# A change to a kernel

A Trainium2 kernel in raw Bass. Each change is traced through the code before it is run; then its result is given, and at the end why.

## The inputs

From the reference program:

~~~python
kernel_name = 'mk_rec_standalone_d1_rec_r8_3a41ec'
~~~

The reference program's inputs, by name, type and shape:

~~~text
r_x: float32 [512, 32, 128]
r_noise: float32 [512, 32, 8]
L0_rec_ln1_w: float32 [128]
L0_rec_ln1_b: float32 [128]
L0_rec_ln2_w: float32 [128]
L0_rec_ln2_b: float32 [128]
L0_rec_Wq: float32 [4, 128, 32]
L0_rec_Wk: float32 [4, 128, 32]
L0_rec_Wv: float32 [4, 128, 32]
L0_rec_Wo: float32 [128, 128]
L0_rec_bo: float32 [128]
L0_rec_Wr: float32 [128, 8]
L0_rec_br: float32 [8]
L0_rec_Wn: float32 [128, 8]
L0_rec_bn: float32 [8]
L0_rec_Wsk: float32 [128, 1]
L0_rec_bsk: float32 [1]
L0_rec_W1: float32 [8, 128, 512]
L0_rec_b1: float32 [8, 512]
L0_rec_W2: float32 [8, 512, 128]
L0_rec_b2: float32 [8, 128]
~~~

## The kernel

This version passes the check below. Parts that the changes do not touch are left out, as marked.

~~~python
from contextlib import ExitStack
import concourse.bass as bass
from concourse import mybir
ALU = mybir.AluOpType
ACT = mybir.ActivationFunctionType
AX = mybir.AxisListType
F32 = mybir.dt.float32
F32R = mybir.dt.float32r
BF16 = mybir.dt.bfloat16
U32 = mybir.dt.uint32
P = 128
EPS = 1e-5
NEG = -1e30
def wait(eng, sem, value):
    if not (isinstance(value, int) and value <= 0):
        eng.wait_ge(sem, value)
def build(nc, x, noise, ln1_w, ln1_b, ln2_w, ln2_b, Wq, Wk, Wv, Wo, bo, Wr, br, Wn, bn, Wsk, bsk,
          W1, b1, W2, b2, out):
    B, T, C = x.shape
    H, _, HS = Wq.shape
    E, _, HF = W1.shape
    K = 2
    N = B * T
    J = 4
    G = J * P
    NG = N // G
    NB = P // T
    CH = HF // P
    MG = K * N // G + E
    ER = N + G
    RW = 132
    LW = 96
    NL = 2 * E + 1
    FAR = 1 << 24
    BLANKS = 5
    SCALE = float(C) ** -0.5
    assert C == P and HS == 32 and T == 32 and H * HS == C and NG % 4 == 0 and MG % 4 == 0
    xt = x.rearrange("b t c -> (b t) c").rearrange("(n p) c -> p n c", p=P)
    noise_t = noise.rearrange("b t e -> (b t) e").rearrange("(n p) e -> p n e", p=P)
    out_t = out.rearrange("b t c -> (b t) c").rearrange("(n p) c -> p n c", p=P)
    rows = nc.dram_tensor("expert_rows", [E * ER + BLANKS * G, RW], F32, kind="Internal").ap()
    results = nc.dram_tensor("expert_results", [K * N, C], F32, kind="Internal").ap()
    results_t = results.rearrange("(k n p) c -> p k n c", k=K, p=P)
    wsplit1 = nc.dram_tensor("split_weights1", [E * P, 2 * HF + CH], F32, kind="Internal").ap()
    wsplit2 = nc.dram_tensor("split_weights2", [E * P, 2 * HF + 1], F32, kind="Internal").ap()
    ctx = ExitStack()
    with ctx:
        def sb(name, shape, dt=F32):
            return ctx.enter_context(nc.sbuf_tensor(name, shape, dt))
        def sem(name):
            return ctx.enter_context(nc.semaphore(name))
        ident = sb("ident", [P, P])
        before = sb("before", [P, P], BF16)
        ones = sb("ones", [P, P], BF16)
        zeros = sb("zeros", [P, P])
        causal = sb("causal", [P, T])
        in_batch = sb("in_batch", [P, NB, T])
        expert_no = sb("expert_no", [P, E])
        wq = sb("wq", [C, H, HS])
        wk = sb("wk", [C, H, HS])
        wv = sb("wv", [C, H, HS])
        wo = sb("wo", [C, C])
        wrouter = sb("wrouter", [C, LW])
        brouter = sb("brouter", [P, NL])
        wq_parts = sb("wq_parts", [C, 2, C], F32R)
        wk_parts = sb("wk_parts", [C, 2, C], F32R)
        bo_rest = sb("bo_rest", [3, 3, C])
        bo_part = sb("bo_part", [3, 3, C], BF16)
        bo_own = sb("bo_own", [3, C])
        bo_rows = sb("bo_rows", [3, J, C], BF16)
        norm1 = sb("norm1", [C, 2])
        norm2 = sb("norm2", [C, 2])
        one = sb("one", [P, 1])
        xres = sb("xres", [P, N // P, C])
        noise_sb = sb("noise_sb", [P, N // P, E])
        gates = sb("gates", [P, N // P, K])
        keep = sb("keep", [P, N // P])
        gdiff = sb("gdiff", [P, N // P])
        gexp = sb("gexp", [P, N // P])
        gden = sb("gden", [P, N // P])
        gfirst = sb("gfirst", [P, N // P])
        gsecond = sb("gsecond", [P, N // P])
        fill = sb("fill", [P, E])
        stats = sb("stats", [P, 2, J, 6])
        moments = sb("moments", [P, 2, J, 2])
        var_eps = sb("var_eps", [P, 2, J])
        log_var = sb("log_var", [P, 2, J])
        rstd0 = sb("rstd0", [P, 2, J])
        newt_a = sb("newt_a", [P, 2, J])
        newt_b = sb("newt_b", [P, 2, J])
        rstd = sb("rstd", [P, 2, J])
        shift = sb("shift", [P, 2, J])
        z1 = sb("z1", [P, 2, J, C])
        z2 = sb("z2", [P, 2, J, C])
        hT = sb("hT", [C, G])
        qT = sb("qT", [C, G])
        kT = sb("kT", [C, G])
        v_sb = sb("v_sb", [P, 2, J, C])
        sc = sb("sc", [P, H, J, T])
        sc_m = sb("sc_m", [P, H, J, T])
        smax = sb("smax", [P, H, J])
        probs = sb("probs", [P, H, J, T])
        psum_row = sb("psum_row", [P, H, J])
        prec = sb("prec", [P, H, J])
        pn = sb("pn", [P, H, J, T])
        pT = sb("pT", [P, 2, H, J, T])
        oT = sb("oT", [C, J, NB, T])
        nT = sb("nT", [C, G])
        logit = sb("logit", [P, J, NL])
        nabs = sb("nabs", [P, J, E])
        nexp = sb("nexp", [P, J, E])
        nlog = sb("nlog", [P, J, E])
        spl = sb("spl", [P, J, E])
        nsp = sb("nsp", [P, J, E])
        noisy = sb("noisy", [P, J, E])
        top = sb("top", [P, J, 8])
        top_i = sb("top_i", [P, J, 8], U32)
        top_f = sb("top_f", [P, K, J])
        far = sb("far", [P, J])
        row_sum = sb("row_sum", [P, K * J])
        hot = sb("hot", [P, K, J, E])
        hot_any = sb("hot_any", [P, J, E], BF16)
        rowno = sb("rowno", [P, J, E])
        rowhot = sb("rowhot", [P, K * J, E])
        rows_of = sb("rows_of", [P, 2, K * J], U32)
        token = sb("token", [P, K, J])
        pay = sb("pay", [P, 2, K, J, RW])
        blocks_of = sb("blocks_of", [P, E])
        over = sb("over", [P, E, NG])
        steps512 = sb("steps512", [P, NG])
        below = sb("below", [P, E, E])
        ends3 = sb("ends3", [P, E, E])
        ends = sb("ends", [P, E])
        block_no = sb("block_no", [P, MG + 1])
        fours = sb("fours", [P, MG // 4])
        fours_used = sb("fours_used", [P, MG // 4])
        fours_sum = sb("fours_sum", [P, 1])
        blocks_more = sb("blocks_more", [P, 1], U32)
        past = sb("past", [P, MG + 1, E])
        jump = sb("jump", [P, E])
        past_jump = sb("past_jump", [P, MG + 1, E])
        exp_f = sb("exp_f", [P, MG + 1])
        weights_at = sb("weights_at", [P, MG + 1], U32)
# ... lines 144 to 170 left out
        ps = ctx.enter_context(nc.psum_tensor("ps", [P, 8, 512], F32))
# ... lines 172 to 196 left out
        s_z1T_made = sem("z1T_made")
        s_hT_made = sem("hT_made")
        s_hT_hi = sem("hT_hi")
        s_hT_lo = sem("hT_lo")
        s_qk_parts = sem("qk_parts")
        s_bo_split = sem("bo_split")
        s_q_made = sem("q_made")
        s_q_copied = sem("q_copied")
        s_k_made = sem("k_made")
        s_k_copied = sem("k_copied")
        s_v_made = sem("v_made")
        s_v_copied = sem("v_copied")
        s_s_made = sem("s_made")
        s_s_masked = sem("s_masked")
        s_s_max = sem("s_max")
        s_s_less = sem("s_less")
        s_exp_made = sem("exp_made")
        s_p_sum = sem("p_sum")
        s_p_inv = sem("p_inv")
        s_p_norm = sem("p_norm")
        s_pT_made = sem("pT_made")
        s_o_made = sem("o_made")
        s_oT_made = sem("oT_made")
        s_wo_made = sem("wo_made")
        s_x1_made = sem("x1_made")
        s_z2T_made = sem("z2T_made")
        s_nT_made = sem("nT_made")
        s_logits_made = sem("logits_made")
        s_route = sem("route")
        s_noise_exp = sem("noise_exp")
        s_noise_log = sem("noise_log")
        s_rank_made = sem("rank_made")
        s_pay_word = sem("pay_word")
        s_token_next = sem("token_next")
        s_pay_made = sem("pay_made")
        s_word_made = sem("word_made")
        s_sent0 = sem("sent0")
        s_sent1 = sem("sent1")
        s_table = sem("table")
        s_gate_exp = sem("gate_exp")
        s_gate = sem("gate")
        s_pads_out = sem("pads_out")
        s_zeros_set = sem("zeros_set")
        s_results_zeroed = sem("results_zeroed")
        s_e_in0 = sem("e_in0")
        s_e_in1 = sem("e_in1")
        s_e_in2 = sem("e_in2")
        s_e_in3 = sem("e_in3")
        s_w1_in0 = sem("w1_in0")
        s_w1_in1 = sem("w1_in1")
        s_w1_in2 = sem("w1_in2")
        s_w1_in3 = sem("w1_in3")
        s_w2_in0 = sem("w2_in0")
        s_w2_in1 = sem("w2_in1")
        s_w2_in2 = sem("w2_in2")
        s_w2_in3 = sem("w2_in3")
        s_words_kept = sem("words_kept")
        s_xgT_made = sem("xgT_made")
        s_x32_made = sem("x32_made")
        s_x_hi = sem("x_hi")
        s_x_lo = sem("x_lo")
        s_h_made = sem("h_made")
        s_h32_made = sem("h32_made")
        s_h_hi = sem("h_hi")
        s_h_lo = sem("h_lo")
        s_y_part = sem("y_part")
        s_yT_made = sem("yT_made")
        s_yrow_made = sem("yrow_made")
        s_yrow_copied = sem("yrow_copied")
        s_res_out0 = sem("res_out0")
        s_res_out1 = sem("res_out1")
        s_res_out2 = sem("res_out2")
        s_res_out3 = sem("res_out3")
        s_f_in0 = sem("f_in0")
        s_f_in1 = sem("f_in1")
        s_f_in2 = sem("f_in2")
        s_f_in3 = sem("f_in3")
        s_f_half = sem("f_half")
        s_f_made = sem("f_made")
        s_f_out0 = sem("f_out0")
        s_f_out1 = sem("f_out1")
        x_in, sent = [s_x_in0, s_x_in1], [s_sent0, s_sent1]
        w1_in, w2_in = [s_w1_in0, s_w1_in1, s_w1_in2, s_w1_in3], [s_w2_in0, s_w2_in1, s_w2_in2, s_w2_in3]
        e_in = [s_e_in0, s_e_in1, s_e_in2, s_e_in3]
        res_out = [s_res_out0, s_res_out1, s_res_out2, s_res_out3]
        f_in, f_out = [s_f_in0, s_f_in1, s_f_in2, s_f_in3], [s_f_out0, s_f_out1]
        Y_BANKS = (4, 7)
        NORM = 7
        ROUTE = 18
        SENT = 16 * K * J
        CONSTS = 16 * 11
        BO_SPLIT = 9
        TABLE = 17
        pay_u = pay[:].bitcast(U32)
        blank_u = blank[:].bitcast(U32)
        def pair(n, par, per):
            if isinstance(n, int):
                return (n // 2) * per
            return n * (per // 2) - par * (per // 2)
        def quad(n, slot, per):
            if isinstance(n, int):
                return (n // 4) * per
            return n * (per // 4) - slot * (per // 4)
        def blocks(eng, body):
            eng.wait_ge(s_table, TABLE)
            used = eng.value_load(blocks_more[0:1, 0:1], min_val=0, max_val=MG - 4) + 4
            for i in range(4):
                body(i, i)
            with eng.Fori(4, MG - 3, 4) as i:
                with eng.If(i < used):
                    for d in range(4):
                        body(i + d, d)
            return used
        def tiles(a, n):
            return a[:, bass.ds(n * J, J), :]
        def tile(a, n, j):
            return a[:, bass.ds(n * J + j, 1), :]
        def pipeline(eng, step):
            for t in range(-2, 5):
                step(t, t % 2)
            with eng.Fori(5, NG - 4, 2) as t:
                step(t, 1)
                step(t + 1, 0)
            for t in range(NG - 3, NG + 3):
                step(t, t % 2)
        def apart(eng, *waits):
            known = [(q, v if isinstance(v, int) else eng.to_reg(v)) for q, v in waits]
            if not all(isinstance(v, int) for _, v in known):
                eng.wait_ge(s_pool_consts, 1)
            for q, v in known:
                wait(eng, q, v)
        def live(n):
            return not isinstance(n, int) or 0 <= n < NG
        def has(i):
            return not isinstance(i, int) or i >= 0
        def upto(n):
            return min(n, NG) if isinstance(n, int) else n
        block = ctx.enter_context(nc.Block())
        @block.sync
        def _(sp):
            def load_x(n, par):
                apart(sp, (s_z1, n - 1))
                sp.dma_start(tiles(xres, n), xt[:, bass.ds(n * J, J), :]).then_inc(x_in[par], 16)
            def zero_results(n):
                sp.dma_start(results[bass.ds(n * K * G, K * G), :].rearrange("(p r) c -> p r c", p=P),
                             zeros[:].unsqueeze(1).to_broadcast([P, K * J, C])).then_inc(s_results_zeroed, 16)
            load_x(0, 0)
            load_x(1, 1)
            sp.dma_start(norm1[:, 0:1], ln1_w.unsqueeze(1)).then_inc(s_consts_in, 16)
            sp.dma_start(norm1[:, 1:2], ln1_b.unsqueeze(1)).then_inc(s_consts_in, 16)
            sp.dma_start(norm2[:, 0:1], ln2_w.unsqueeze(1)).then_inc(s_consts_in, 16)
            sp.dma_start(norm2[:, 1:2], ln2_b.unsqueeze(1)).then_inc(s_consts_in, 16)
            sp.dma_start(wq[:], Wq.rearrange("h c s -> c h s")).then_inc(s_consts_in, 16)
            sp.dma_start(wk[:], Wk.rearrange("h c s -> c h s")).then_inc(s_consts_in, 16)
            sp.dma_start(wv[:], Wv.rearrange("h c s -> c h s")).then_inc(s_consts_in, 16)
            sp.dma_start(wo[:], Wo).then_inc(s_consts_in, 16)
            sp.wait_ge(s_router_zeroed, 1)
            sp.dma_start(wrouter[:, 0:E], Wr).then_inc(s_consts_in, 16)
            sp.dma_start(wrouter[:, E:2 * E], Wn).then_inc(s_consts_in, 16)
            sp.dma_start(wrouter[:, 2 * E:NL], Wsk).then_inc(s_consts_in, 16)
            sp.dma_start(bo_rest[:, 0], bo.partition_broadcast(3)).then_inc(s_biases_in, 16)
            sp.dma_start(brouter[:, 0:E], br.partition_broadcast(P)).then_inc(s_biases_in, 16)
            sp.dma_start(brouter[:, E:2 * E], bn.partition_broadcast(P)).then_inc(s_biases_in, 16)
            sp.dma_start(brouter[:, 2 * E:NL], bsk.partition_broadcast(P)).then_inc(s_biases_in, 16)
            sp.dma_start(noise_sb[:], noise_t).then_inc(s_noise_in, 16)
            sp.wait_ge(s_zeros_set, 1)
            with sp.Fori(2, NG - 1, 2) as n:
                load_x(n, 0)
                zero_results(n)
                load_x(n + 1, 1)
                zero_results(n + 1)
            zero_results(0)
            zero_results(1)
            with nc.allow_non_contiguous_dma(reason="a few KB of biases"):
                for e in range(E):
                    sp.dma_start(bias_t[:, e, 0:CH], b1[e].rearrange("(k p) -> p k", p=P)).then_inc(s_biases_in, 16)
                    sp.dma_start(bias_t[:, e, CH:CH + 1], b2[e].unsqueeze(1)).then_inc(s_biases_in, 16)
            sp.wait_ge(s_biases_in, 16 * (4 + 2 * E))
            with nc.allow_non_contiguous_dma(reason="a few KB of biases"):
                sp.dma_start(wsplit1.rearrange("(e p) w -> p e w", p=P)[:, :, 2 * HF:],
                             bias_t[:, :, 0:CH]).then_inc(s_bias_out, 16)
                sp.dma_start(wsplit2.rearrange("(e p) w -> p e w", p=P)[:, :, 2 * HF:],
                             bias_t[:, :, CH:CH + 1]).then_inc(s_bias_out, 16)
            sp.wait_ge(s_blank_word, 1)
            for e in range(BLANKS):
                sp.dma_start(rows[E * ER + e * G:E * ER + (e + 1) * G, :].rearrange("(p j) c -> p j c", j=J),
                             blank[:]).then_inc(s_blank_out, 16)
            sp.wait_ge(s_table, TABLE)
            for e in range(E):
                first = sp.value_load(fill_u[0:1, e:e + 1], min_val=0, max_val=E * ER - G)
                sp.dma_start(rows[bass.ds(first, G), :].rearrange("(p j) c -> p j c", j=J),
                             blank[:]).then_inc(s_pads_out, 16)
            sp.wait_ge(s_blank_out, 16 * BLANKS)
            sp.wait_ge(s_pads_out, 16 * E)
            sp.wait_ge(s_bias_out, 32)
            sp.wait_ge(s_cut_out, 32 * E)
            for q in sent:
                sp.wait_ge(q, SENT * NG // 2)
            def load_block(i, slot):
                row = sp.value_load(rows_at[0:1, bass.ds(i, 1)], min_val=0, max_val=E * ER + (BLANKS - 1) * G)
                at = sp.value_load(weights_at[0:1, bass.ds(i, 1)], min_val=0, max_val=(E - 1) * P)
                apart(sp, (s_x32_made, i - 3),
                          (s_words_kept, i - 3))
                sp.dma_start(xg[slot], rows[bass.ds(row, G), :].rearrange("(p j) c -> p j c", j=J)
                             ).then_inc(e_in[slot], 16)
                apart(sp, (s_yT_made, i - 3))
                sp.dma_start(w1x[:, slot].bitcast(F32), wsplit1[bass.ds(at, P), :]).then_inc(w1_in[slot], 16)
                sp.dma_start(w2x[:, slot].bitcast(F32), wsplit2[bass.ds(at, P), :]).then_inc(w2_in[slot], 16)
            load_block(0, 0)
            used = blocks(sp, lambda i, slot: load_block(i + 1, (slot + 1) % 4))
            apart(sp, *[(q, used * (16 * J // 4)) for q in res_out])
            def load_results(n, slot):
                apart(sp, (s_f_made, n - 3))
                for k in range(K):
                    sp.dma_start(yin[slot][:, k], results_t[:, k, bass.ds(n * J, J), :]).then_inc(f_in[slot], 16)
            for n in range(4):
                load_results(n, n)
            with sp.Fori(4, NG - 3, 4) as n:
                for d in range(4):
                    load_results(n + d, d)
        @block.tensor
        def _(pe):
            def transposes(to, of, ready):
                for j in range(J):
                    m = nc.tensor.transpose(to[:, j * P:(j + 1) * P], of[:, j], ident[:])
                m.then_inc(ready, 1)
            def step(t, par):
                odd = 1 - par
                def scores(j):
                    if not live(t):
                        return
                    for b in range(NB):
                        for h in range(H):
                            at = slice(j * P + b * T, j * P + (b + 1) * T)
                            m = nc.tensor.matmul(ps[b * T:(b + 1) * T, h, j * T:(j + 1) * T],
                                                 qT[h * HS:(h + 1) * HS, at], kT[h * HS:(h + 1) * HS, at],
                                                 start=True, stop=True,
                                                 tile_position=(h * HS, b * T))
                    if j == J - 1:
                        m.then_inc(s_s_made, 1)
                def values(j):
                    if not live(t - 1):
                        return
                    for h in range(H):
                        for b in range(NB):
                            m = nc.tensor.matmul(ps[h * HS:(h + 1) * HS, b, P + j * T:P + (j + 1) * T],
                                                 v_sb[b * T:(b + 1) * T, odd, j, h * HS:(h + 1) * HS],
                                                 pT[b * T:(b + 1) * T, odd, h, j, :], start=True, stop=True,
                                                 tile_position=(b * T, h * HS))
                    if j == J - 1:
                        m.then_inc(s_o_made, 1)
                def projection(bank, parts):
                    nc.tensor.matmul(ps[:, bank, :], parts[:, 0], hT_hi, start=True, stop=False)
                    nc.tensor.matmul(ps[:, bank, :], parts[:, 1], hT_hi, start=False, stop=False)
                    return nc.tensor.matmul(ps[:, bank, :], parts[:, 0], hT_lo, start=False, stop=True)
                if live(t):
                    apart(pe, (s_k_copied, t + 1),
                              (s_oT_made, t - 1),
                              (s_s_masked, t))
                scores(0)
                n = t - 3
                if live(n):
                    pe.wait_ge(s_nT_made, n + 1)
                    wait(pe, s_route, n * ROUTE)
                    for j in range(J):
                        m = nc.tensor.matmul(ps[:, 7, j * LW:(j + 1) * LW], nT[:, j * P:(j + 1) * P], wrouter[:],
                                             start=True, stop=True)
                    m.then_inc(s_logits_made, 1)
                n = t + 1
                if live(n):
                    pe.wait_ge(s_z1, n + 1)
                    wait(pe, s_x1_made, n - 2)
                    transposes(ps[:, 4, :], z1[:, odd], s_z1T_made)
                scores(1)
                scores(2)
                if live(n):
                    pe.wait_ge(s_hT_made, n + 1)
                    wait(pe, s_v_copied, n)
                    for j in range(J):
                        m = nc.tensor.matmul(ps[:, 5, j * P:(j + 1) * P], hT[:, j * P:(j + 1) * P],
                                             wv[:].rearrange("c h s -> c (h s)"), start=True, stop=True)
                    m.then_inc(s_v_made, 1)
                scores(3)
                if live(n):
                    pe.wait_ge(s_hT_lo, n + 1)
                    projection(4, wq_parts).then_inc(s_q_made, 1)
                    wait(pe, s_nT_made, n - 3)
                    projection(6, wk_parts).then_inc(s_k_made, 1)
                if live(t - 1):
                    apart(pe, (s_pT_made, t),
                              (s_s_masked, upto(t + 1)))
                values(0)
                values(1)
                n = t - 2
                if live(n):
                    pe.wait_ge(s_z2, n + 1)
                    wait(pe, s_k_copied, upto(n + 4))
                    transposes(ps[:, 6, :], z2[:, par], s_z2T_made)
                values(2)
                values(3)
                n = t - 3
                if live(n):
                    pe.wait_ge(s_route, n * ROUTE + 12)
                    wait(pe, s_route, n * ROUTE)
                    for j in range(J):
                        rank = ps[:, 7, 384 + j * E:384 + (j + 1) * E]
                        nc.tensor.matmul(rank, before[:], hot_any[:, j, :], start=True, stop=(j == 0))
                        for i in range(j):
                            nc.tensor.matmul(rank, ones[:], hot_any[:, i, :], start=False, stop=(i == j - 1))
                    for j in range(J):
                        m = nc.tensor.matmul(ps[:, 7, 416:416 + E], ones[:], hot_any[:, j, :],
                                             start=(j == 0), stop=(j == J - 1))
                    m.then_inc(s_rank_made, 1)
                n = t - 1
                if live(n):
                    pe.wait_ge(s_oT_made, n + 1)
                    wait(pe, s_q_copied, upto(n + 3))
                    nc.tensor.matmul(ps[:, 4, :], ones[0:3, :], bo_rows[:].rearrange("p j c -> p (j c)"),
                                     start=True, stop=False)
                    for j in range(J):
                        m = nc.tensor.matmul(ps[:, 4, j * P:(j + 1) * P], oT[:, j].rearrange("c b t -> c (b t)"),
                                             wo[:], start=False, stop=(j == J - 1))
                    m.then_inc(s_wo_made, 1)
            pe.wait_ge(s_pool_consts, 1)
            pe.wait_ge(s_consts_in, CONSTS)
            pe.wait_ge(s_qk_parts, 4)
            pe.wait_ge(s_bo_split, BO_SPLIT)
            pipeline(nc.tensor, step)
            def rows_in(i, slot):
                pe.wait_ge(e_in[slot], quad(i, slot, 16) + 16)
                wait(pe, s_x32_made, i)
                transposes(ps[:, 5, :], xg[slot][:, :, 0:C], s_xgT_made)
            def rows_out(i):
                wait(pe, s_yT_made, i + 1)
                wait(pe, s_yrow_copied, i)
                transposes(ps[:, 6, :], yT[:].rearrange("c (j p) -> c j p", j=J), s_yrow_made)
            def first_layer(i, slot, c):
                par = slot % 2
                w_hi = w1x[:, slot, c * P:(c + 1) * P]
                w_lo = w1x[:, slot, HF + c * P:HF + (c + 1) * P]
                if c == 0:
                    pe.wait_ge(s_x_lo, i + 1)
                    pe.wait_ge(w1_in[slot], quad(i, slot, 16) + 16)
                wait(pe, s_h_hi, (i - 1) * CH + c + 1)
                nc.tensor.matmul(ps[:, c, :], w_hi, xhi[:, par], start=True, stop=False)
                nc.tensor.matmul(ps[:, c, :], w_hi, xlo[:, par], start=False, stop=False)
                nc.tensor.matmul(ps[:, c, :], w_lo, xhi[:, par], start=False, stop=True).then_inc(s_h_made, 1)
            def second_layer(i, slot, c):
                w_hi = w2x[:, slot, c * P:(c + 1) * P]
                w_lo = w2x[:, slot, HF + c * P:HF + (c + 1) * P]
                if c == 0:
                    pe.wait_ge(w2_in[slot], quad(i, slot, 16) + 16)
                    wait(pe, s_yT_made, i - 1)
                pe.wait_ge(s_h_lo, i * CH + c + 1)
                bank = Y_BANKS[slot % 2]
                nc.tensor.matmul(ps[:, bank, :], w_hi, hhi[:, c], start=(c == 0), stop=False)
                nc.tensor.matmul(ps[:, bank, :], w_lo, hhi[:, c], start=False, stop=False)
                nc.tensor.matmul(ps[:, bank, :], w_hi, hlo[:, c], start=False, stop=(c == CH - 1)).then_inc(s_y_part, 1)
            def experts(i, slot):
                for c in range(CH):
                    if has(i - 1):
                        second_layer(i - 1, (slot - 1) % 4, c)
                    first_layer(i, slot, c)
                    if c == 0 and has(i - 2):
                        rows_out(i - 2)
                    if c == 1:
                        rows_in(i + 1, (slot + 1) % 4)
            pe.wait_ge(s_route, NG * ROUTE)
            pe.wait_ge(s_x1_made, NG)
            pe.wait_ge(s_nT_made, NG)
            rows_in(0, 0)
            used = blocks(nc.tensor, experts)
            for c in range(CH):
                second_layer(used - 1, 3, c)
                if c == 0:
                    rows_out(used - 2)
            rows_out(used - 1)
        @block.scalar
        def _(act):
            def norm_rows(z, which, n):
                for j in range(J):
                    m = nc.scalar.activation(z[:, j:j + 1], tile(xres, n, j), ACT.Identity,
                                             bias=shift[:, which, j:j + 1], scale=rstd[:, which, j:j + 1])
                return m
            def step(t, par):
                odd = 1 - par
                which = slice(0 if live(t + 2) else 1, 2 if live(t - 2) else 1)
                n = t + 1
                if live(n):
# ... lines 586 to 654 left out
            def affine_rows(i):
                act.wait_ge(s_xgT_made, i + 1)
                wait(act, s_x_lo, i)
                nc.scalar.activation(x32[:], ps[:, 5, :], ACT.Identity, bias=norm2[:, 1:2],
                                     scale=norm2[:, 0:1]).then_inc(s_x32_made, 1)
            def experts(i, slot):
                for c in range(CH):
                    act.wait_ge(s_h_made, i * CH + c + 1)
                    wait(act, s_h_lo, i * CH + c - 1)
                    b1_c = w1x[:, slot, 2 * HF + c:2 * HF + c + 1].bitcast(F32)
                    nc.scalar.activation(h32[:, c % 2], ps[:, c, :], ACT.Relu, bias=b1_c).then_inc(s_h32_made, 1)
                    wait(act, s_y_part, (i - 1) * CH + c + 1)
                    nc.scalar.activation(hhi[:, c], ps[:, c, :], ACT.Relu, bias=b1_c).then_inc(s_h_hi, 1)
                    if c == 1:
                        affine_rows(i + 1)
            affine_rows(0)
            blocks(nc.scalar, experts)
            def store(n, par):
                act.wait_ge(s_f_made, n + 1)
                act.dma_start(out_t[:, bass.ds(n * J, J), :], fin[:, par]).then_inc(f_out[par], 16)
# ... lines 675 to 680 left out
        def _(dve):
            ev = nc.vector
            def step(t, par):
                odd = 1 - par
                norms = [(w, n) for w, n in ((1, t - 2), (0, t + 2)) if live(n)]
                which = slice(0 if live(t + 2) else 1, 2 if live(t - 2) else 1)
                base = (t + 2) * NORM
                n = t - 2
# ... lines 689 to 865 left out
            ev.scalar_tensor_tensor(rows_at[:], block_no[:], float(G), row_part[:], ALU.mult,
                                    ALU.add).then_inc(s_table, 1)
            ev.tensor_copy(fill_u[:], fill[:]).then_inc(s_table, 1)
            ev.tensor_tensor(fours_used[:], fours[:], ends[:, E - 1:E].to_broadcast([P, MG // 4]),
                             ALU.is_lt).then_inc(s_table, 1)
            dve.wait_ge(s_table, 14)
            ev.tensor_reduce(fours_sum[:], fours_used[:], AX.X, ALU.add).then_inc(s_table, 1)
            dve.wait_ge(s_table, 15)
            ev.tensor_scalar(fours_sum[:], fours_sum[:], 1.0, 4.0, ALU.max, ALU.mult).then_inc(s_table, 1)
            dve.wait_ge(s_table, 16)
            ev.tensor_scalar(blocks_more[:], fours_sum[:], -4.0, None, ALU.add).then_inc(s_table, 1)
            dve.wait_ge(s_gate_exp, 1)
            ev.tensor_scalar(gden[:], gexp[:], 1.0, None, ALU.add).then_inc(s_gate, 1)
            dve.wait_ge(s_gate, 1)
            ev.reciprocal(gfirst[:], gden[:]).then_inc(s_gate, 1)
            dve.wait_ge(s_gate, 2)
            ev.tensor_tensor(gates[:, :, 0], gfirst[:], keep[:], ALU.mult).then_inc(s_gate, 1)
            ev.tensor_tensor(gsecond[:], gexp[:], gfirst[:], ALU.mult).then_inc(s_gate, 1)
            dve.wait_ge(s_gate, 4)
            ev.tensor_tensor(gates[:, :, 1], gsecond[:], keep[:], ALU.mult).then_inc(s_gate, 1)
            dve.wait_ge(s_gate, 5)
            def split_rows(i, par):
                dve.wait_ge(s_x32_made, i + 1)
                wait(dve, s_h_made, (i - 1) * CH)
                ev.tensor_copy(xhi[:, par], x32[:]).then_inc(s_x_hi, 1)
                dve.wait_ge(s_x_hi, i + 1)
                ev.tensor_tensor(xlo[:, par], x32[:], xhi[:, par].bitcast(F32), ALU.subtract).then_inc(s_x_lo, 1)
            def copy_yT(i, slot):
                dve.wait_ge(s_y_part, (i + 1) * CH)
                wait(dve, s_yrow_made, i)
                ev.tensor_scalar(yT[:], ps[:, Y_BANKS[slot % 2], :], w2x[:, slot, 2 * HF:2 * HF + 1].bitcast(F32), None,
                                 ALU.add).then_inc(s_yT_made, 1)
            def copy_rows(i, slot):
                dve.wait_ge(s_yrow_made, i + 1)
                wait(dve, res_out[slot], quad(i, slot, 16 * J))
                ev.tensor_copy(yrow[slot].rearrange("p j c -> p (j c)"), ps[:, 6, :]).then_inc(s_yrow_copied, 1)
            def keep_words(i, slot):
                dve.wait_ge(e_in[slot], quad(i, slot, 16) + 16)
                wait(dve, res_out[slot], quad(i, slot, 16 * J))
                ev.tensor_copy(words[:, slot], xg[slot][:, :, C].bitcast(U32)).then_inc(s_words_kept, 1)
            def experts(i, slot):
                par = slot % 2
                for c in range(CH):
                    if c == 3 and has(i - 1):
                        copy_yT(i - 1, (slot - 1) % 4)
                    dve.wait_ge(s_h_hi, i * CH + c + 1)
                    wait(dve, s_y_part, (i - 1) * CH + c + 1)
                    ev.tensor_tensor(hlo[:, c], h32[:, c % 2], hhi[:, c].bitcast(F32), ALU.subtract).then_inc(s_h_lo, 1)
                    if c == 0 and has(i - 2):
                        copy_rows(i - 2, (slot - 2) % 4)
                    if c == 1:
                        split_rows(i + 1, 1 - par)
                keep_words(i + 1, (slot + 1) % 4)
            split_rows(0, 0)
            keep_words(0, 0)
            used = blocks(nc.vector, experts)
            copy_rows(used - 2, 2)
            copy_yT(used - 1, 3)
            copy_rows(used - 1, 3)
            def combine(n, slot):
                par = slot % 2
                dve.wait_ge(f_in[slot], quad(n, slot, 16 * K) + 16 * K)
                for j in range(J):
                    m = ev.scalar_tensor_tensor(half[:, par, j:j + 1], yin[slot][:, 0, j:j + 1],
                                                tile(gates, n, j)[:, 0, 0:1], tile(xres, n, j), ALU.mult, ALU.add)
                m.then_inc(s_f_half, 1)
                dve.wait_ge(s_f_half, n + 1)
                wait(dve, f_out[par], pair(n, par, 16))
                for j in range(J):
                    m = ev.scalar_tensor_tensor(fin[:, par, j:j + 1], yin[slot][:, 1, j:j + 1],
                                                tile(gates, n, j)[:, 0, 1:2], half[:, par, j:j + 1], ALU.mult, ALU.add)
                m.then_inc(s_f_made, 1)
            for n in range(4):
                combine(n, n)
            with nc.vector.Fori(4, NG - 3, 4) as n:
                for d in range(4):
                    combine(n + d, d)
        @block.gpsimd
        def _(pool):
            g = nc.gpsimd
            g.memset(wrouter[:], 0.0).then_inc(s_router_zeroed, 1)
            g.memset(ident[:], 0.0).then_inc(s_ident_set, 1)
            g.memset(in_batch[:], 0.0).then_inc(s_mask_set, 1)
            g.memset(before[:], 1.0).then_inc(s_mask_set, 1)
            g.memset(below[:], 1.0).then_inc(s_mask_set, 1)
            g.memset(ones[:], 1.0)
            g.memset(one[:], 1.0)
            g.memset(zeros[:], 0.0).then_inc(s_zeros_set, 1)
            g.iota(expert_no[:], [[1, E]], base=1, channel_multiplier=0, allow_small_or_imprecise_dtypes=True)
            g.iota(fill[:], [[ER, E]], base=0, channel_multiplier=0, allow_small_or_imprecise_dtypes=True)
            g.iota(region_no[:], [[ER, E]], base=0, channel_multiplier=0, allow_small_or_imprecise_dtypes=True)
            g.iota(steps512[:], [[G, NG]], base=0, channel_multiplier=0, allow_small_or_imprecise_dtypes=True)
            g.iota(fours[:], [[4, MG // 4]], base=0, channel_multiplier=0, allow_small_or_imprecise_dtypes=True)
            g.iota(block_no[:], [[1, MG + 1]], base=0, channel_multiplier=0, allow_small_or_imprecise_dtypes=True)
            pool.wait_ge(s_ident_set, 1)
            g.affine_select(ident[:], ident[:], pattern=[[-1, P]], compare_op=ALU.not_equal, fill=1.0, base=0,
                            channel_multiplier=1)
            pool.wait_ge(s_mask_set, 3)
            g.affine_select(in_batch[:], in_batch[:], pattern=[[-T, NB], [-1, T]], compare_op=ALU.is_ge, fill=NEG,
                            base=0, channel_multiplier=1).then_inc(s_batch_mask, 1)
            pool.wait_ge(s_batch_mask, 1)
            g.affine_select(in_batch[:], in_batch[:], pattern=[[-T, NB], [0, T]], compare_op=ALU.is_ge, fill=0.0,
                            base=0, channel_multiplier=1)
            g.affine_select(before[:], before[:], pattern=[[1, P]], compare_op=ALU.is_gt, fill=0.0, base=0,
                            channel_multiplier=-1)
            g.affine_select(below[:], below[:], pattern=[[1, E], [-1, E]], compare_op=ALU.is_ge, fill=0.0, base=0,
                            channel_multiplier=0).then_inc(s_pool_consts, 1)
            g.iota(token[:], [[N, K], [P, J]], base=0, channel_multiplier=1,
                   allow_small_or_imprecise_dtypes=True).then_inc(s_token_next, 1)
            g.memset(pay[:], 0.0).then_inc(s_pay_zeroed, 1)
            g.memset(blank[:], 0.0).then_inc(s_blank_set, 1)
            pool.wait_ge(s_blank_set, 1)
            g.iota(blank_u[:, :, C:C + 1], [[0, J]], base=FAR, channel_multiplier=0).then_inc(s_blank_word, 1)
            def load_raw(e):
                pool.dma_start(wraw[:, 0:HF], W1[e]).then_inc(s_raw_in, 16)
                pool.dma_start(wraw[:, HF:2 * HF].rearrange("p (k c) -> p k c", c=C),
                               W2[e].rearrange("(k p) c -> p k c", p=P)).then_inc(s_raw_in, 16)
            def split_weights(e):
                pool.wait_ge(s_raw_in, 32 * (e + 1))
                wait(pool, s_cut_out, 32 * e)
                raw = wraw[:].rearrange("p (w f) -> p w f", w=2)
                g.tensor_copy(wcut[:, :, 0:HF], raw).then_inc(s_cut_high, 1)
                pool.wait_ge(s_cut_high, e + 1)
                g.tensor_tensor(wcut[:, :, HF:2 * HF], raw, wcut[:, :, 0:HF].bitcast(F32),
                                ALU.subtract).then_inc(s_cut_low, 1)
                pool.wait_ge(s_cut_low, e + 1)
                for w, split in enumerate((wsplit1, wsplit2)):
                    pool.dma_start(split[e * P:(e + 1) * P, 0:2 * HF], wcut[:, w].bitcast(F32)).then_inc(s_cut_out, 16)
                if e + 1 < E:
                    load_raw(e + 1)
            def step(t, par):
                odd = 1 - par
                n = t
                if live(n):
                    apart(pool, (s_p_inv, n + 1),
                                (s_pT_made, n))
                    g.tensor_tensor(pn[:], probs[:], prec[:].unsqueeze(3).to_broadcast([P, H, J, T]),
                                    ALU.mult).then_inc(s_p_norm, 1)
                n = t - 3
                if live(n):
                    apart(pool, (sent[odd], pair(n, odd, SENT)),
                                (s_token_next, n + 1))
                    g.tensor_copy(pay_u[:, odd, :, :, C], token[:]).then_inc(s_word_made, 1)
                    apart(pool, (s_word_made, n + 1))
                    g.tensor_scalar(token[:], token[:], float(G), None, ALU.add).then_inc(s_token_next, 1)
                    apart(pool, (s_route, n * ROUTE + 18),
                                (s_pay_made, n + 1))
                    for k in range(K):
                        for j in range(J):
                            g.indirect_dma_start(rows, bass.IndirectOffsetOnAxis(
                                ap=rows_of[:, odd, k * J + j:k * J + j + 1], axis=0),
                                pay[:, odd, k, j, :], None, bounds_check=E * ER - 1,
                                oob_is_err=False).then_inc(sent[odd], 16)
                if isinstance(t, int):
                    e = t + 2 if t < NG // 2 else t - (NG - 3) + 7
                    if e < E:
                        split_weights(e)
            pool.wait_ge(s_pay_zeroed, 1)
            pool.wait_ge(s_biases_in, 16 * 4)
            load_raw(0)
            pipeline(nc.gpsimd, step)
            def scatter(i, slot):
                apart(pool, (s_yrow_copied, i + 1))
                for j in range(J):
                    g.indirect_dma_start(results, bass.IndirectOffsetOnAxis(
                        ap=words[:, slot, j:j + 1], axis=0),
                        yrow[slot][:, j, :], None, bounds_check=K * N - 1,
                        oob_is_err=False).then_inc(res_out[slot], 16)
            def experts(i, slot):
                if has(i - 2):
                    scatter(i - 2, (slot - 2) % 4)
            pool.wait_ge(s_results_zeroed, 16 * NG)
            used = blocks(nc.gpsimd, experts)
            scatter(used - 2, 2)
            scatter(used - 1, 3)
_INS = ['r_x', 'r_noise', 'L0_rec_ln1_w', 'L0_rec_ln1_b', 'L0_rec_ln2_w', 'L0_rec_ln2_b', 'L0_rec_Wq', 'L0_rec_Wk',
        'L0_rec_Wv', 'L0_rec_Wo', 'L0_rec_bo', 'L0_rec_Wr', 'L0_rec_br', 'L0_rec_Wn', 'L0_rec_bn', 'L0_rec_Wsk',
        'L0_rec_bsk', 'L0_rec_W1', 'L0_rec_b1', 'L0_rec_W2', 'L0_rec_b2']
def kernel(**inputs):
# ... lines 1045 to 1050 left out
    for name in _INS:
        a = _np.ascontiguousarray(inputs[name])
        arrays[f"in_{name}"] = a
        args.append(nc.dram_tensor(f"in_{name}", a.shape, _mybir.dt.from_np(a.dtype), kind="ExternalInput").ap())
    out = nc.dram_tensor("out_0", inputs['r_x'].shape, _mybir.dt.float32, kind="ExternalOutput").ap()
# ... lines 1056 to 1059 left out
~~~

## The check

Each version is built for the chip and then run in the instruction-level simulator with its race detector on. The run must end, and the outputs must be finite and agree with the reference within bounds. A version can fail by a data race, a semaphore race, a deadlock, NaN or inf, wrong values, a read of memory that it has not written, or a refusal by the build. The simulator fills memory that was never written with NaN and refuses most reads of bytes that still belong to an earlier tile.

## Change 1, to the kernel above

~~~diff
--- before.py
+++ after.py
@@ -53,6 +53,7 @@
         before = sb("before", [P, P], BF16)
         ones = sb("ones", [P, P], BF16)
         zeros = sb("zeros", [P, P])
+        filler = sb("filler", [P, 2 * P], BF16)
         causal = sb("causal", [P, T])
         in_batch = sb("in_batch", [P, NB, T])
         expert_no = sb("expert_no", [P, E])
@@ -281,6 +282,7 @@
         res_out = [s_res_out0, s_res_out1, s_res_out2, s_res_out3]
         f_in, f_out = [s_f_in0, s_f_in1, s_f_in2, s_f_in3], [s_f_out0, s_f_out1]
         Y_BANKS = (4, 7)
+        B0, B1, B2, B3 = 4, 4, 4, 0
         NORM = 7
         ROUTE = 18
         SENT = 16 * K * J
@@ -445,6 +447,9 @@
                                                  tile_position=(b * T, h * HS))
                     if j == J - 1:
                         m.then_inc(s_o_made, 1)
+                def busy(times):
+                    for _ in range(times):
+                        nc.tensor.matmul(ps[:, 0, 2 * P:4 * P], ones[:], filler[:], start=True, stop=True)
                 def projection(bank, parts):
                     nc.tensor.matmul(ps[:, bank, :], parts[:, 0], hT_hi, start=True, stop=False)
                     nc.tensor.matmul(ps[:, bank, :], parts[:, 1], hT_hi, start=False, stop=False)
@@ -486,14 +491,18 @@
                     apart(pe, (s_pT_made, t),
                               (s_s_masked, upto(t + 1)))
                 values(0)
+                busy(B0)
                 values(1)
                 n = t - 2
                 if live(n):
                     pe.wait_ge(s_z2, n + 1)
                     wait(pe, s_k_copied, upto(n + 4))
                     transposes(ps[:, 6, :], z2[:, par], s_z2T_made)
+                busy(B1)
                 values(2)
+                busy(B2)
                 values(3)
+                busy(B3)
                 n = t - 3
                 if live(n):
                     pe.wait_ge(s_route, n * ROUTE + 12)
@@ -950,6 +959,7 @@
             g.memset(below[:], 1.0).then_inc(s_mask_set, 1)
             g.memset(ones[:], 1.0)
             g.memset(one[:], 1.0)
+            g.memset(filler[:], 1.0)
             g.memset(zeros[:], 0.0).then_inc(s_zeros_set, 1)
             g.iota(expert_no[:], [[1, E]], base=1, channel_multiplier=0, allow_small_or_imprecise_dtypes=True)
             g.iota(fill[:], [[ER, E]], base=0, channel_multiplier=0, allow_small_or_imprecise_dtypes=True)
~~~

### Trace

1. The diff, hunk by hunk:
   - adds SBUF `filler` `[P, 2*P]` BF16, 512 bytes per partition;
   - adds `B0, B1, B2, B3 = 4, 4, 4, 0`;
   - adds `busy(times)`: matmuls `ones` by `filler` into `ps[:, 0, 256:512]` (bank 0), with no wait and no increment;
   - calls `busy` after `values(0)`, after the z2 transposes, after `values(2)` and after `values(3)`, at the body level of `step`;
   - adds a Pool memset of `filler` before `zeros`.

2. Operands. The stationary operand is `ones` [128,128] BF16 and the moving one is [128,256] BF16. The output is fp32, 256 columns, 1 KiB at byte 1024 of bank 0. It stays inside one 2 KiB bank, and both inputs start at partition 0. This is legal.

3. Who writes `filler`? Pool does, before `below`'s affine_select, which carries `s_pool_consts`. The PE runs `pe.wait_ge(s_pool_consts, 1)` before `pipeline`. Pool order alone is not a barrier between its cores, but each core finishes its own memset share before its share of the later affine_select, and completion of that needs all eight cores. The first read at t=-2 is therefore covered. The name `filler` is used nowhere else in the printed lines.

4. Are live values overwritten in bank 0? `scores` writes bank h, columns j*32, so 0..127. `values` writes bank b, columns 128 + j*32, so 128..255. `busy` takes 256..511, which are disjoint. Its `start=True` clears the whole bank's bits, as the Trainium skill's PSUM page states, but every scores and values matmul is also `start=True, stop=True`. In the pipeline no open sum lives in bank 0, and its accumulating groups are in banks 4, 6 and 7. Values stay right.

5. Bank conflicts, middle trip t=6. Before `values(0)` the PE waits `s_pT_made >= 6` and `s_s_masked >= 7`, so the reader of scores 6 has left banks 0..3. The oT copy of tile 4 was awaited in step 5 by `pe.wait_ge(s_oT_made, 5)`. The next reader of bank 0 needs `s_o_made`, incremented by the last matmul of `values(3)`, and B3=0 puts nothing behind it. Matmuls complete in order, so all 12 fillers are finished by then. The middle trip closes.

6. Tail. At t=NG, `live(NG-1)` holds: the waits run and `s_oT_made >= NG` is awaited before the last wo group. At t=NG+1 and NG+2 there are no guards, but scores NG-1 are masked and oT NG-1 is read. The experts rewrite bank 0 on the same engine and signal `s_h_made` afterwards. This is quiet.

7. Head. At t=-2 and t=-1 no scores exist yet, so bank 0 has no reader. At t=0, `live(0)` is true: scores 0..3 run and the last increments `s_s_made` to 1. From there the mask reader may read banks 0..3, columns 0..127. The guard is `if live(t - 1): apart(pe, (s_pT_made, t), (s_s_masked, upto(t + 1)))`, and `live(-1)` is false, so it is skipped. `values` returns at once too, as in the old code, where nothing then touched bank 0. The new `busy(B0)`, `busy(B1)` and `busy(B2)` are outside the condition: 12 writes to bank 0, all four quadrants.

8. Does another wait in step 0 order them? After `scores(3)` stands `pe.wait_ge(s_hT_lo, 2)` for n=1, then projections into banks 4 and 6; `wait(pe, s_nT_made, -2)` drops out. The z2 block has n=-2, not live. Only `s_hT_lo` could help, and only if its producer comes after the mask read on the same engine, or behind a wait for it. The scalar and vector `step` bodies are partly left out, so that order is not visible. The next explicit `s_s_masked` wait is `(s_s_masked, 1)` at t=1, after the 12 fillers.

9. Would disjoint columns excuse it? The Trainium skill's PSUM page says that any two engines on one bank and quadrant at once collide, disjoint columns included. The old waits agree: `values` waits for `s_s_masked` although it writes columns 128..255 and the mask reads 0..127, and scores waits for `s_oT_made` likewise. Those waits exist to keep engines apart by bank.

10. Space grows by 512 bytes; the total cannot be formed since the declarations are partly left out. No semaphore is changed, so counts and deadlock behaviour stay.

11. Weighing. Steady state and tail close. Step t=0 leaves filler writes in bank 0 with no printed order against the reader of scores 0. The forecast is a PSUM bank conflict, met first there; the remaining doubt is an implied order through `s_hT_lo` in lines left out.

Verdict before the run: it fails with a data race (chance of passing: 23 in 100).

### Result

The version failed with a data race.

~~~text
PsumBankConflict: PSUM bank conflict (core 0): DVE READ(ps) and the earlier PE WRITE(ps) both use PSUM bank 0, partitions 0-31, and nothing orders them: the earlier instruction is PE instruction #128 and engine DVE is only synchronized with PE instructions through #110.
Prior Instruction I-889 :  PE Matmult out=[dt.float32@ps_set+256:[[4096, 128], [1, 256]]] in=[dt.bfloat16@filler_set:[[256, 128], [1, 256]], dt.bfloat16@ones_set:[[128, 128], [1, 128]]] start_tensor_calc=True stop_tensor_calc=True tile_size=(128, 128) tile_position=(0, 0) 
Current Instruction I-4345 : DVE TensorTensor wait:S[s_made]>=1 out=[dt.float32@sc_set:[[512, 128], [1, 512]]] in=[dt.float32@ps_set:[[4096, 128], [512, 4], [1, 128]], dt.float32@causal_set:[[32, 128], [0, 4], [0, 4], [1, 32]]] op=AluOpType.add  update:S[s_masked]++1
~~~

## Trying a fix

Steps 7 and 8 found this fault. PE #110 is the last matmul of `scores(3)` at t=0, and #128 is the last of that step's 12 fillers. The DVE add into `sc` waits only for `s_made` >= 1, which #110 satisfies, so #128 is unordered with its bank 0 read.

~~~diff
--- before.py
+++ after.py
@@ -491,4 +491,6 @@
                     apart(pe, (s_pT_made, t),
                               (s_s_masked, upto(t + 1)))
+                elif live(t):
+                    wait(pe, s_s_masked, t + 1)
                 values(0)
                 busy(B0)
~~~

The new branch runs only at t=0, where it waits for `s_s_masked` >= 1 before the first filler. Every filler is kept, and later steps already have this wait. The mask needs scores 0, issued earlier, so a deadlock is unlikely, though the DVE order before the mask is left out. No count or space changes. Later reads of `oT` are covered by `s_oT_made`. A second hidden conflict is the small remaining risk. Chance of passing: 92 in 100.

The patched version passed the check.

The patch cures the fault: the run confirms that one wait orders the fillers of t=0, with no deadlock, and that the middle and tail pass; it was not run on a chip. It gives up only the overlap of those fillers with the mask add, since step 1 waits for the same count before its scores. "later steps already have this wait" is false for t=NG+1 and t=NG+2: `live(t - 1)` fails there, and the masks were already awaited at t=NG.

## Why change 1 failed

The deciding rule is in the message and in the Trainium skill's PSUM page: two engines on one bank and quadrant need an order, disjoint columns included. Before the change, `values` returned at once at t=0, so nothing behind the skipped guard touched bank 0 there, and the scores of step 1 waited for the first mask themselves.

A chip would be exposed too: by that page an overlap raises `PSUM_COLLISION` and spoils the read. Whether the timing overlaps there is not run.

The trace in hindsight. The forecast was right and by the real cause. Steps 7 to 9 decided it. Step 8 left open, because the scalar and vector `step` bodies are partly left out, whether `pe.wait_ge(s_hT_lo, 2)` ordered the mask read before the fillers; "nothing orders them" settles that it does not. Step 7 took the mask reader from semaphore names and waits, and the message confirms it. The closings in steps 5 and 6 for the middle and tail hold in the patched version, which passed with all fillers kept.

To carry over. When matmuls are added to a software-pipelined step, check in every trip, the prologue and epilogue included, that each is ordered against every access by another engine to the same PSUM bank and quadrant, whatever columns that access uses.
